# A change to a kernel

A Trainium2 kernel in raw Bass. Each change is traced through the code before it is run; then its result is given, and at the end why.

## The inputs

From the reference program:

~~~python
kernel_name = 'mk_adj_preln_d1_adj_512_03c6d8'
_drawn_inputs = setup_inputs
def setup_inputs(seed: int = 0):
    np.random.seed(seed)
    _w = jnp.asarray
    def _rec_inputs():
        import jax
        import jax.numpy as jnp
        _gk = jax.random.key(seed)
        x = 7.34e-05 + 1 * jax.random.normal(jax.random.fold_in(_gk, 1), (16, 1024, 512), jnp.float32)
        _w = (1.0 + jnp.arange(1024, dtype=jnp.float32)) ** -0.5
        _w = _w / _w.mean()
        _pij = jnp.clip(0.015625 * _w[:, None] * _w[None, :], 0.0, 1.0)
        _a = jax.random.uniform(jax.random.fold_in(_gk, 2), (1024, 1024)) < _pij
        _a = jnp.logical_or(_a, jnp.swapaxes(_a, -1, -2))
        _a = jnp.logical_or(_a, jnp.eye(1024, dtype=bool))
        _af = _a.astype(jnp.float32)
        adj = _af
        return x, adj
    x, adj = _rec_inputs()
    def _L0_gnn_setup():
        import jax, jax.numpy as jnp
        import numpy as np
        B, N, D, H = (16, 1025, 512, 8)
        LN_EPS = 1e-05
        def _make_mask(key, n):
            n_proto = n - 1
            adj = jax.random.bernoulli(key, 0.03, (n_proto, n_proto)).astype(jnp.float32)
            adj = jnp.clip(adj + adj.T + jnp.eye(n_proto, dtype=jnp.float32), 0.0, 1.0)
            mask = jnp.zeros((n, n), dtype=jnp.float32)
            mask = mask.at[0, :].set(1.0).at[:, 0].set(1.0)
            mask = mask.at[1:, 1:].set(adj)
            return mask
        key = jax.random.key(seed)
        ks = jax.random.split(key, 7)
        s = 1.0 / np.sqrt(D)
        return {'x': jax.random.normal(ks[0], (B, N, D), dtype=jnp.float32), 'w_qkv': jax.random.uniform(ks[1], (D, 3 * D), dtype=jnp.float32, minval=-s, maxval=s), 'w_proj': jax.random.uniform(ks[2], (D, D), dtype=jnp.float32, minval=-s, maxval=s), 'b_proj': jnp.zeros((D,), dtype=jnp.float32), 'ln_gamma': jnp.ones((D,), dtype=jnp.float32), 'ln_beta': jnp.zeros((D,), dtype=jnp.float32), 'attn_mask': _make_mask(ks[3], N)}
    _L0_gnn_all = _L0_gnn_setup()
    _L0_gnn_in = {k: v for k, v in _L0_gnn_all.items() if k in ('w_qkv', 'w_proj', 'b_proj', 'ln_gamma', 'ln_beta', )}
    del _L0_gnn_all
    return {
        "x": x,
        "adj": adj,
        "L0_gnn_w_qkv": _L0_gnn_in["w_qkv"],
        "L0_gnn_w_proj": _L0_gnn_in["w_proj"],
        "L0_gnn_b_proj": _L0_gnn_in["b_proj"],
        "L0_gnn_ln_gamma": _L0_gnn_in["ln_gamma"],
        "L0_gnn_ln_beta": _L0_gnn_in["ln_beta"],
    }
def setup_inputs(seed=0):
    import zlib
    import numpy as np
    out = dict(_drawn_inputs(seed))
    spreads = {'L0_gnn_b_proj': (0.0, 0.1), 'L0_gnn_ln_gamma': (1.0, 0.2), 'L0_gnn_ln_beta': (0.0, 0.1)}
    factors = {}
    for name, (base, spread) in spreads.items():
        noise = np.random.default_rng([zlib.crc32(name.encode()), seed]).standard_normal(out[name].shape)
        drawn = base * np.exp(spread * noise) if base else spread * noise
        out[name] = jnp.asarray(drawn.astype(out[name].dtype))
    for name, factor in factors.items():
        out[name] = (out[name] * factor).astype(out[name].dtype)
    return out
~~~

## The kernel

This version passes the check below. Parts that the changes do not touch are left out, as marked.

~~~python
from contextlib import ExitStack
import numpy as np
import concourse.bass as bass
from concourse import mybir
P = 128
B, N, D = 16, 1024, 512
HEADS = 8
HD = D // HEADS
TILES = N // P
KT = D // P
PAIRS = HEADS // 2
CHUNKS = TILES // 2
SLOTS = PAIRS * TILES
HALF = N // 2
RING = 4
F32 = mybir.dt.float32
F16 = mybir.dt.float16
BF16 = mybir.dt.bfloat16
I32 = mybir.dt.int32
ALU = mybir.AluOpType
ACT = mybir.ActivationFunctionType
AX_X = mybir.AxisListType.X
RMAX = bass.bass_isa.ReduceOp.max
EPS = 1e-5
ATT_LOG2_SCALE = 3
assert 4**ATT_LOG2_SCALE == HD
MASKED = -(2.0 ** 126)
HUGE = 3e38
# ... lines 29 to 31 left out
OUT_OF_PSUM = 2.0 ** (ATT_LOG2 - H_SCALE_LOG2)
P_SCALE = 2.0 ** 14
MANT = 23
SLOT = (
# ... lines 36 to 43 left out
)
assert len(SLOT) == SLOTS
FIRST = (
    (("qk", 0, 3), 0), (("v", 0, 1), 0), (("v", 0, 2), 0), (("v", 0, 3), 0), (("qk", 1, 0), 0),
    (("qk", 1, 1), 0), (("qk", 1, 2), 0), (("qk", 1, 3), 0), None, None, None,
)
HT_AT = {20 + t: t for t in range(TILES)}
STATS_AT = {12 + t: t for t in range(TILES)}
LOAD_AT = {22: (0, 0), 23: (1, 0), 24: (2, 0), 25: (3, 0), 2: (4, -1), 4: (5, -1), 5: (6, -1), 7: (7, -1)}
STORE_AT = {1: 0, 2: 1, 3: 2, 5: 3, 7: 4, 9: 5, 11: 6, 13: 7}
def unit_at(s, first, last):
    if first and s < len(FIRST):
        return FIRST[s]
    unit, of = SLOT[s]
    if last and (of > 0 or of == 0 and unit[0] == "proj"):
        return None
    return unit, of
def unit_before(s, first, last):
    if s:
        return unit_at(s - 1, first, last)
    if first:
        return None
    unit, of = SLOT[SLOTS - 1]
    return unit, of - 1
def build(nc, x, adj, w_qkv, w_proj, b_proj, gamma, beta, out):
    x_tiles = x.rearrange("b (t p) d -> (b t) p d", p=P)
    out_tiles = out.rearrange("b (t p) d -> (b t) p d", p=P)
    with ExitStack() as ctx:
        def sb(name, shape, dt):
            return ctx.enter_context(nc.sbuf_tensor(name, shape, dt))
        def psum(name, shape, dt):
            return ctx.enter_context(nc.psum_tensor(name, shape, dt))
        def sem(name):
            return ctx.enter_context(nc.semaphore(name))
# ... lines 78 to 82 left out
        bias_b = sb("bias_b", [P, D], F32)
        gamma_b = sb("gamma_b", [P, D], F32)
        beta_b = sb("beta_b", [P, D], F32)
        ident = sb("ident", [P, P], F32)
# ... lines 87 to 90 left out
        k_hi = sb("k_hi", [P, 2, N], F16)
        k_lo = sb("k_lo", [P, 2, N], F16)
        v = sb("v", [P, 2, 2, TILES, 2 * P], F16)
        probs_even = sb("probs_even", [P, 2, N], F32)
        pt = sb("pt", [P, 2, 2, 2, TILES, 2 * P], F16)
        ot_hi = sb("ot_hi", [P, PAIRS, N], F16)
        ot_lo = sb("ot_lo", [P, PAIRS, N], F16)
        xt = sb("xt", [P, RING, D], F32)
        o_t = sb("o_t", [P, 2, D], F32)
        norm_t = sb("norm_t", [P, D], F32)
        neg_max = sb("neg_max", [P, 2], F32)
        row_sum = sb("row_sum", [P, RING, 2], F32)
        inv_sum = sb("inv_sum", [P, 2, 2, 2], F32)
        inv_b = sb("inv_b", [P, 2, 2 * P], F32)
        o_f = sb("o_f", [P, 2, 2 * P], F32)
        x_st = sb("x_st", [P, 2, 6], F32)
        x_mv = sb("x_mv", [P, 2, 2], F32)
        x_aff = sb("x_aff", [P, 2, 4], F32)
        o_st = sb("o_st", [P, 2, 6], F32)
        o_mv = sb("o_mv", [P, 2, 2], F32)
        o_aff = sb("o_aff", [P, 2, 2], F32)
        minus_half = sb("minus_half", [P, 1], F32)
        minus_one = sb("minus_one", [P, 1], F32)
        eps = sb("eps", [P, 1], F32)
        w_stage = sb("w_stage", [P, KT, 3 * D], F32)
        x_next = w_stage[:].rearrange("p k n -> p (k n)")[:, 0:TILES * D].rearrange("p (t n) -> p t n", t=TILES)
        probs = (probs_even[:], w_stage[:].rearrange("p k n -> p (k n)")[:, TILES * D:].rearrange("p (h n) -> p h n", h=2))
        wo_stage = v[:, 1].rearrange("p e t n -> p (e t n)").bitcast(F32).rearrange("p (k n) -> p k n", k=KT)
# ... lines 119 to 132 left out
        inv_rows = nc.dram_tensor("inv_rows", (2, 2, 2 * P), F32).ap()
# ... lines 134 to 153 left out
        w_top_ready = sem("w_top_ready")
        w_max_ready = sem("w_max_ready")
        scale_ready = sem("scale_ready")
        w_high = sem("w_high")
        w_ready = sem("w_ready")
        mask_ready = sem("mask_ready")
        scores_ready = sem("scores_ready")
        masked = sem("masked")
        exp_ready = sem("exp_ready")
        inverted = sem("inverted")
        inv_out = sem("inv_out")
        inv_back = sem("inv_back")
        transposed = sem("transposed")
        pt_high = sem("pt_high")
        pt_ready = sem("pt_ready")
        heads_ready = sem("heads_ready")
        o_scaled = sem("o_scaled")
        ot_high = sem("ot_high")
        ot_ready = sem("ot_ready")
        done = {k: sem(f"{k}_done") for k in ("ht", "qk", "v", "proj")}
        high = {k: sem(f"{k}_high") for k in ("ht", "qk", "v")}
# ... lines 175 to 188 left out
        x_plus_o = sem("x_plus_o")
        o_gamma = sem("o_gamma")
        out_ready = sem("out_ready")
        carried = sem("carried")
        block = ctx.enter_context(nc.Block())
        def count(unit, b):
            if unit[0] in ("proj", "ht"):
                return b * TILES + unit[1] + 1
            if unit[0] == "qk":
                return (b * PAIRS + unit[1]) * 4 + unit[2] + 1
            return (b * 2 + unit[1]) * 4 + unit[2] + 1
        def since(eng, signal, n):
            if isinstance(n, int) and n <= 0:
                return
            eng.wait_ge(signal, n)
        def carry_wait():
            nc.vector.sem_inc(carried, 1)
        def ln_tile(t, first):
            return xt[:, t % RING, :] if first else x_next[:, t, :]
        def res_load(b, t):
            return 2 * (b + 1) + t // RING + 1
        def stores(b, t):
            return 2 * b + t // RING + 1
        def run(batch):
            for b in range(B):
                batch(b, b == 0, b == B - 1)
        @block.sync
        def _(sp):
            def load_x_next(b, half):
                tiles = slice(half * TILES // 2, (half + 1) * TILES // 2)
                x_rows = x[b].rearrange("(t p) d -> p t d", p=P)
                sp.dma_start(x_next[:, tiles, :], x_rows[:, tiles, :]).then_inc(x_next_loaded[half], 16)
            def load_res(b, t):
                r = t % RING
                if t >= RING:
                    sp.wait_ge(out_stored[r], 16 * stores(b, t - RING))
                elif isinstance(b, int) and b == 0:
                    sp.wait_ge(done["ht"], t + RING + 1)
                else:
                    sp.wait_ge(out_stored[r], 16 * stores(b - 1, t + RING))
                sp.dma_start(xt[:, r, :], x_tiles[b * TILES + t]).then_inc(x_loaded[r], 16)
            def store(b, t):
                r = t % RING
                sp.wait_ge(out_ready, b * TILES + t + 1)
                sp.dma_start(out_tiles[b * TILES + t], xt[:, r, :]).then_inc(out_stored[r], 16)
            def turn_sums(n):
                sp.wait_ge(inverted, n + 1)
                since(sp, inv_back, 32 * (n - 1))
                with nc.allow_non_contiguous_dma("one element for each row"):
                    sp.dma_start(inv_rows[n % 2].rearrange("h (s p) -> p (h s)", p=P),
                                 inv_sum[:, n % 2].rearrange("p h s -> p (h s)")).then_inc(inv_out, 16)
            def spread_sums(n):
                sp.wait_ge(inv_out, 16 * (n + 1))
                since(sp, o_scaled, n - 1)
                for h in range(2):
                    sp.dma_start(inv_b[h * HD:(h + 1) * HD, n % 2, :],
                                 inv_rows[n % 2, h:h + 1, :].broadcast_to([HD, 2 * P])).then_inc(inv_back, 16)
            def batch(b, first, last):
                if first:
                    sp.wait_ge(w_ready, KT)
                for s in range(SLOTS):
                    if s in STORE_AT and not first:
                        store(b - 1, STORE_AT[s])
                    if s in LOAD_AT:
                        t, of = LOAD_AT[s]
                        if not (first and of < 0 or last and of == 0):
                            load_res(b + of, t)
                    if s == 2:
                        if not first:
                            sp.wait_ge(done["ht"], count(("ht", TILES - 1), b))
                        for half in range(2):
                            load_x_next(b if last else b + 1, half)
                    n = (b * SLOTS + s) // 2 - 1
                    if n >= 0:
                        if s % 2 == 0:
                            turn_sums(n)
                        else:
                            spread_sums(n)
            for t in range(RING):
                sp.dma_start(xt[:, t, :], x_tiles[t]).then_inc(x_loaded[t], 16)
            w_rows = w_qkv.rearrange("(k p) n -> k p n", p=P)
            for k in range(KT):
                sp.dma_start(w_stage[:, k, :], w_rows[k]).then_inc(w_loaded[k], 16)
            for t in range(RING, TILES):
                sp.wait_ge(done["ht"], t - RING + 1)
                sp.dma_start(xt[:, t % RING, :], x_tiles[t]).then_inc(x_loaded[t % RING], 16)
            adj_rows = adj.rearrange("(t p) n -> p t n", p=P)
            for half in range(2):
                tiles = slice(half * TILES // 2, (half + 1) * TILES // 2)
                sp.dma_start(adj_stage[:, tiles, :], adj_rows[:, tiles, :]).then_inc(adj_loaded[half], 16)
            sp.dma_start(wo_stage, w_proj.rearrange("(k p) n -> p k n", p=P)).then_inc(w_out_loaded, 16)
            for row, tile, signal in ((b_proj, bias_b, bias_loaded), (gamma, gamma_b, gamma_loaded),
                                      (beta, beta_b, beta_loaded)):
                sp.dma_start(tile[:], row.rearrange("(a n) -> a n", a=1).broadcast_to([P, D])).then_inc(signal, 16)
            run(batch)
            turn_sums(B * SLOTS // 2 - 1)
            spread_sums(B * SLOTS // 2 - 1)
            for t in range(TILES):
                sp.wait_ge(out_ready, (B - 1) * TILES + t + 1)
                sp.dma_start(out_tiles[(B - 1) * TILES + t], x_next[:, t, :]).then_inc(out_stored[t % RING], 16)
            for r in range(RING):
                sp.wait_ge(out_stored[r], 16 * stores(B - 1, RING + r))
        @block.tensor
        def _(pe):
            def scores(b, s):
                w, j = s // TILES, s % TILES
                a, rows = w % 2, slice(j * P, (j + 1) * P)
                if j == 0:
                    pe.wait_ge(read["qk"], (b * PAIRS + w) * 4 + 3)
                if j == TILES // 2:
                    pe.wait_ge(read["qk"], (b * PAIRS + w) * 4 + 4)
                since(pe, exp_ready, 2 * (b * SLOTS + s))
                for n in range(2):
                    keys = slice(n * HALF, (n + 1) * HALF)
                    for i, (q, k) in enumerate(((q_lo, k_hi), (q_hi, k_lo), (q_hi, k_hi))):
                        for h in range(2):
                            part = slice(h * HD, (h + 1) * HD)
                            last = nc.tensor.matmul(ps_s[:, h, keys], q[part, a, rows], k[part, a, keys],
                                                    start=(i == 0), stop=(i == 2))
                last.then_inc(scores_ready, 1)
            def transposes(g, h):
                m = 2 * g + h
                pe.wait_ge(exp_ready, m + 1)
                for half in range(2):
                    since(pe, pt_ready, 2 * m - 1 + half)
                    for i in range(4):
                        t = half * 4 + i
                        last = nc.tensor.transpose(ps_t[:, half, i, :], probs[g % 2][:, h, t * P:(t + 1) * P], ident[:])
                    last.then_inc(transposed, 1)
            def values(b, w, c, part):
                n = (b * PAIRS + w) * CHUNKS + c
                if part == 0:
                    pe.wait_ge(pt_ready, 8 * (n + 1))
                    since(pe, o_scaled, n)
                if c == 0 and w % 2 == 0:
                    pe.wait_ge(read["v"], (b * 2 + w // 2) * 4 + 2 * part + 2)
# ... lines 325 to 333 left out
            def values_of(b, s, first):
                part = (s + 1) % 2
                n = s // 2 - 2 if part else (s - 3) // 2
                if n >= 0:
                    values(b, n // CHUNKS, n % CHUNKS, part)
                elif not first:
                    values(b - 1, PAIRS - 1, CHUNKS + n, part)
            def split_matmuls(dst, stationary, moving, tiles):
                for k in tiles:
                    for sa, mo in ((0, 1), (1, 0), (0, 0)):
                        last = nc.tensor.matmul(dst, stationary(k, sa), moving(k, mo), start=(k == 0 and mo == 1),
                                                stop=(k == KT - 1 and sa == mo))
                return last
# ... lines 347 to 376 left out
            def h_transposes(b, t, tile, bank):
                pe.wait_ge(h_ready, b * TILES + t + 1)
                for k in range(KT):
                    last = nc.tensor.transpose(bank[:, k * P:(k + 1) * P], tile[:, k * P:(k + 1) * P], ident[:])
                last.then_inc(done["ht"], 1)
            def batch(b, first, last):
                before = (("v", 0, 0), 0) if first else (SLOT[SLOTS - 1][0], b - 1)
                for s in range(SLOTS):
                    g = b * SLOTS + s
                    behind = s > 0 or not first
                    here = unit_at(s, first, last)
                    if first and s == SLOTS - 2:
                        pe.wait_ge(w_ready, KT + 1)
                    scores(b, s)
                    if behind:
                        transposes(g - 1, 0)
                    if here:
                        do(here[0], 0, 1, b + here[1], before, ps_f[:])
                    if behind:
                        transposes(g - 1, 1)
                    values_of(b, s, first)
                    if here:
                        before = (here[0], b + here[1])
                    if s in HT_AT and not last:
                        t = HT_AT[s]
                        pe.wait_ge(read[before[0][0]], count(*before))
                        h_transposes(b + 1, t, x_next[:, t, :], ps_f[:])
                        before = (("ht", t), b + 1)
            pe.wait_ge(ident_ready, 1)
            for t in range(TILES):
                if t >= len(spare):
                    pe.wait_ge(read["ht"], t - len(spare) + 1)
                h_transposes(0, t, xt[:, t % RING, :], spare[t % len(spare)])
            for k in range(KT):
                pe.wait_ge(w_ready, k + 1)
# ... lines 412 to 416 left out
            for h in range(2):
                transposes(B * SLOTS - 1, h)
            values(B - 1, PAIRS - 1, CHUNKS - 2, 1)
            for part in range(2):
                values(B - 1, PAIRS - 1, CHUNKS - 1, part)
            for t in range(TILES):
                n = t - len(spare)
                before = (("proj", n), B - 1) if n >= 0 else None
                do(("proj", t), 0, 1, B - 1, before, spare[t % len(spare)])
        @block.vector
        def _(dve):
            def invert_sums(n):
                dve.wait_ge(exp_ready, 4 * n + 4)
                since(dve, inv_out, 16 * (n - 1))
                nc.vector.reciprocal(inv_sum[:, n % 2].rearrange("p h s -> p s h"),
                                     row_sum[:, 2 * n % RING:2 * n % RING + 2, :]).then_inc(inverted, 1)
            def low_transposed(g, h, j, chunk):
                c, col = j // 2 % 2, j % 2 * P
                for half in range(2):
                    tiles = slice(half * 4, half * 4 + 4)
                    dve.wait_ge(pt_high, 2 * (2 * g + h) + half + 1)
                    nc.vector.scalar_tensor_tensor(
                        out=pt[:, c, 1, h, tiles, col:col + P], in0=ps_t[:, half, :, :], scalar=P_SCALE,
                        in1=pt[:, c, 0, h, tiles, col:col + P], op0=ALU.mult, op1=ALU.subtract).then_inc(pt_ready, 1)
            def mask_and_max(g, h, j, first_window):
                if first_window and h == 0:
                    dve.wait_ge(mask_ready, j + 1)
                dve.wait_ge(scores_ready, g + 1)
                carry_wait()
                nc.vector.tensor_tensor_reduce(ps_s[:, h, :], ps_s[:, h, :], mask[:, j, :], score_scale[:],
                                               HUGE, ALU.add, ALU.min, neg_max[:, h:h + 1]).then_inc(masked, 1)
            def scale_heads(n):
                dve.wait_ge(heads_ready, n + 1)
                dve.wait_ge(inv_back, 32 * (n + 1))
                since(dve, ot_ready, n - 1)
                nc.vector.scalar_tensor_tensor(out=o_f[:, n % 2, :], in0=ps_o[:], scalar=1.0 / P_SCALE,
                                               in1=inv_b[:, n % 2, :], op0=ALU.mult,
                                               op1=ALU.mult).then_inc(o_scaled, 1)
            def low_ht(b, t, bank):
                dve.wait_ge(high["ht"], b * TILES + t + 1)
                rows = slice(t * P, (t + 1) * P)
                nc.vector.scalar_tensor_tensor(
                    out=ht_lo[:, :, rows], in0=bank.rearrange("p (k n) -> p k n", k=KT),
                    scalar=2.0 ** H_SCALE_LOG2, in1=ht_hi[:, :, rows], op0=ALU.mult,
                    op1=ALU.subtract).then_inc(read["ht"], 1)
            def take(unit, b, bank):
                kind, n = unit[0], count(unit, b)
                dve.wait_ge(done[kind], n)
                if kind == "proj":
                    t = unit[1]
                    dve.wait_ge(x_plus_o, n)
                    nc.vector.scalar_tensor_tensor(
                        out=o_t[:, t % 2, :], in0=bank, scalar=proj_scale[:].bitcast(F32), in1=bias_b[:],
                        op0=ALU.mult, op1=ALU.add).then_inc(read[kind], 1)
                elif kind == "qk":
                    _, pair, i = unit
                    to, of = (q_lo, q_hi) if i % 2 else (k_lo, k_hi)
                    rows = slice(i // 2 * HALF, (i // 2 + 1) * HALF)
                    dve.wait_ge(high[kind], n)
                    nc.vector.scalar_tensor_tensor(
                        out=to[:, pair % 2, rows], in0=bank, scalar=OUT_OF_PSUM,
                        in1=of[:, pair % 2, rows], op0=ALU.mult, op1=ALU.subtract).then_inc(read[kind], 1)
                else:
                    _, half, i = unit
                    dve.wait_ge(high[kind], n)
                    tiles = slice(2 * i, 2 * i + 2)
                    nc.vector.scalar_tensor_tensor(
                        out=v[:, half, 1, tiles, :], in0=bank.rearrange("p (e n) -> p e n", e=2), scalar=OUT_OF_PSUM,
                        in1=v[:, half, 0, tiles, :], op0=ALU.mult, op1=ALU.subtract).then_inc(read[kind], 1)
            def o_statistics(t, n):
                dve.wait_ge(read["proj"], n)
                nc.vector.bn_stats(o_st[:, t % 2, :], o_t[:, t % 2, :]).then_inc(o_stats, 1)
                dve.wait_ge(o_stats, n)
                carry_wait()
                nc.vector.bn_aggr(o_mv[:, t % 2, :], o_st[:, t % 2, :]).then_inc(o_moments, 1)
            def standardise(b, t):
                n = b * TILES + t + 1
                dve.wait_ge(o_dev, n)
                since(dve, out_ready, n - 1)
                nc.vector.tensor_scalar(norm_t[:], o_t[:, t % 2, :], o_mv[:, t % 2, 0:1], o_aff[:, t % 2, 1:2],
                                        ALU.subtract, ALU.mult).then_inc(o_normed, 1)
            def x_statistics(b, t):
                n = b * TILES + t + 1
                first = isinstance(b, int) and b == 0
                if first:
                    dve.wait_ge(x_loaded[t % RING], 16 * (t // RING + 1))
                else:
                    dve.wait_ge(x_next_loaded[t // (TILES // 2)], 16 * b)
                since(dve, x_affine, n - 2)
                nc.vector.bn_stats(x_st[:, t % 2, :], ln_tile(t, first)).then_inc(x_stats, 1)
                dve.wait_ge(x_stats, n)
                carry_wait()
                nc.vector.bn_aggr(x_mv[:, t % 2, :], x_st[:, t % 2, :]).then_inc(x_moments, 1)
            def batch(b, first, last):
                for s in range(SLOTS):
                    g = b * SLOTS + s
                    here, prior = unit_at(s, first, last), unit_before(s, first, last)
                    behind = s > 0 or not first
                    j, chunk = (s - 1) % TILES, b * (SLOTS // 2) + (s - 1) // 2
                    if s % 2 and g >= 5:
                        scale_heads((g - 5) // 2)
                    mask_and_max(g, 0, s % TILES, first and s < TILES)
                    mask_and_max(g, 1, s % TILES, first and s < TILES)
                    if behind:
                        low_transposed(g - 1, 0, j, chunk)
                    if here:
                        take(here[0], b + here[1], ps_f[:])
                    if here and here[0][0] == "proj":
                        o_statistics(here[0][1], count(here[0], b + here[1]))
                    if prior and prior[0][0] == "proj":
                        standardise(b + prior[1], prior[0][1])
                    if s in STATS_AT and not last:
                        x_statistics(b + 1, STATS_AT[s])
                    if s % 2 == 0 and g >= 2:
                        invert_sums(g // 2 - 1)
                    if behind:
                        low_transposed(g - 1, 1, j, chunk)
                    if s in HT_AT and not last:
                        low_ht(b + 1, HT_AT[s], ps_f[:])
                    if first and s == 1:
                        largest_w_proj()
                        nc.vector.sem_inc(w_top_ready, 1)
                    if first and s == 4:
                        scale(1)
                    if first and s == 7:
                        low_w_proj()
            steps = [0]
            def prep(instruction):
                instruction.then_inc(w_prep, 1)
                steps[0] += 1
                dve.wait_ge(w_prep, steps[0])
            def largest_w_proj():
                dve.wait_ge(w_out_loaded, 16)
                prep(nc.vector.tensor_scalar(w_abs, wo_stage.rearrange("p k n -> p (k n)").bitcast(I32), 0x7FFFFFFF,
                                             None, ALU.bitwise_and))
                prep(nc.vector.tensor_reduce(w_top[:, 1:2], w_abs.bitcast(F32), AX_X, ALU.max))
            def scale(matrix):
                a = slice(matrix, matrix + 1)
                dve.wait_ge(w_max_ready, matrix + 1)
                prep(nc.vector.tensor_scalar(top_bits[:, a], w_all[:, a].bitcast(I32), 0x7F800000, None,
                                             ALU.bitwise_and))
                prep(nc.vector.tensor_scalar(clamped_bits[:, a], top_bits[:, a], float(80 << MANT), None, ALU.max))
                nc.vector.tensor_scalar(w_scale[:, a], clamped_bits[:, a], -1.0, float((254 + W_TOP_LOG2) << MANT),
                                        ALU.mult, ALU.add).then_inc(scale_ready, 1)
                dve.wait_ge(scale_ready, matrix + 1)
            def low_w_qkv(k):
                dve.wait_ge(w_high, k + 1)
                nc.vector.scalar_tensor_tensor(out=w_lo[:, k, :], in0=w_stage[:, k, :],
                                               scalar=w_scale[:, 0:1].bitcast(F32), in1=w_hi[:, k, :],
                                               op0=ALU.mult, op1=ALU.subtract).then_inc(w_ready, 1)
            def low_w_proj():
                dve.wait_ge(w_high, KT + 1)
                nc.vector.scalar_tensor_tensor(
                    out=wo_lo[:].rearrange("p k n -> p (k n)"), in0=wo_stage.rearrange("p k n -> p (k n)"),
                    scalar=w_scale[:, 1:2].bitcast(F32), in1=wo_hi[:].rearrange("p k n -> p (k n)"),
                    op0=ALU.mult, op1=ALU.subtract).then_inc(w_ready, 1)
                prep(nc.vector.tensor_scalar(product_bits[:, 1:2], clamped_bits[:, 0:1],
                                             -float((127 + 2 * W_TOP_LOG2 + ATT_LOG2) << MANT), None, ALU.add))
                prep(nc.vector.tensor_tensor(proj_scale[:], product_bits[:, 1:2], clamped_bits[:, 1:2], ALU.add))
            x_statistics(0, 0)
            x_statistics(0, 1)
# ... lines 578 to 590 left out
                low_w_qkv(k)
            prep(nc.vector.tensor_scalar(
                product_bits[:, 0:1], clamped_bits[:, 0:1], 2.0,
                -float((127 + 2 * (W_TOP_LOG2 + ATT_LOG2) + ATT_LOG2_SCALE) << MANT), ALU.mult, ALU.add))
            prep(nc.vector.tensor_scalar(score_scale[:], product_bits[:, 0:1].bitcast(F32), -1.0, None, ALU.mult))
            for i in range(3):
                take(("qk", 0, i), 0, spare_qk[i])
            take(("v", 0, 0), 0, ps_f[:])
            dve.wait_ge(bias_loaded, 16)
            run(batch)
            g = B * SLOTS - 1
            invert_sums(g // 2)
            for h in range(2):
                low_transposed(g, h, TILES - 1, g // 2)
            for n in (g // 2 - 1, g // 2):
                scale_heads(n)
            for t in range(TILES + 1):
                n = (B - 1) * TILES + t + 1
                if t < TILES:
                    if t >= 2:
                        dve.wait_ge(o_normed, n - 2)
                    take(("proj", t), B - 1, spare[t % len(spare)])
                    o_statistics(t, n)
                if t:
                    dve.wait_ge(o_dev, n - 1)
                    dve.wait_ge(x_plus_o, n - 1 + 2)
                    dve.wait_ge(o_normed, n - 1)
                    nc.vector.scalar_tensor_tensor(
                        out=x_next[:, t - 1, :], in0=norm_t[:], scalar=o_aff[:, (t - 1) % 2, 1:2],
                        in1=x_next[:, t - 1, :], op0=ALU.mult, op1=ALU.add).then_inc(out_ready, 1)
                if t < TILES:
                    dve.wait_ge(o_moments, n)
                    dve.wait_ge(out_ready, n - 1)
                    nc.vector.scalar_tensor_tensor(
                        out=norm_t[:], in0=o_t[:, t % 2, :], scalar=o_mv[:, t % 2, 0:1], in1=gamma_b[:],
                        op0=ALU.subtract, op1=ALU.mult).then_inc(o_normed, 1)
        @block.scalar
        def _(act):
            def high_ht(b, t, bank):
                act.wait_ge(done["ht"], b * TILES + t + 1)
                rows = slice(t * P, (t + 1) * P)
                nc.scalar.activation(ht_hi[:, :, rows], bank.rearrange("p (k n) -> p k n", k=KT),
                                     ACT.Copy, scale=2.0 ** H_SCALE_LOG2).then_inc(high["ht"], 1)
            def high_v(unit, b, bank):
                _, half, i = unit
                act.wait_ge(done["v"], count(unit, b))
                nc.scalar.activation(v[:, half, 0, 2 * i:2 * i + 2, :], bank.rearrange("p (e n) -> p e n", e=2),
                                     ACT.Copy, scale=OUT_OF_PSUM).then_inc(high["v"], 1)
            def high_qk(unit, b, bank):
                _, pair, i = unit
                to = q_hi if i % 2 else k_hi
                rows = slice(i // 2 * HALF, (i // 2 + 1) * HALF)
                act.wait_ge(done["qk"], count(unit, b))
                nc.scalar.activation(to[:, pair % 2, rows], bank, ACT.Copy, scale=OUT_OF_PSUM).then_inc(high["qk"], 1)
            def copy_transposed(g, h, j, chunk):
                if j % 2 == 0 and h == 0:
                    since(act, heads_ready, chunk - 1)
                    if isinstance(chunk, int) and chunk < 2:
                        act.wait_ge(mask_ready, TILES // 2 * (chunk + 1))
                c, col = j // 2 % 2, j % 2 * P
                for half in range(2):
                    act.wait_ge(transposed, 2 * (2 * g + h) + half + 1)
                    nc.scalar.activation(pt[:, c, 0, h, half * 4:half * 4 + 4, col:col + P], ps_t[:, half, :, :],
                                         ACT.Copy, scale=P_SCALE).then_inc(pt_high, 1)
            def high_heads(n):
                w, c = n // CHUNKS % PAIRS, n % CHUNKS
                act.wait_ge(o_scaled, n + 1)
                nc.scalar.activation(ot_hi[:, w, c * 2 * P:(c + 1) * 2 * P], o_f[:, n % 2, :],
                                     ACT.Copy).then_inc(ot_high, 1)
            def exponential(g, h):
                m = 2 * g + h
                act.wait_ge(masked, m + 1)
                since(act, transposed, 2 * (m - 4) + 2)
                nc.scalar.activation(probs[g % 2][:, h, :], ps_s[:, h, :], ACT.Exp,
                                     bias=neg_max[:, h:h + 1], scale=-1.0,
                                     accum_out=row_sum[:, g % RING, h:h + 1]).then_inc(exp_ready, 1)
            def relu_norm(b, t):
                act.wait_ge(x_affine, b * TILES + t + 1)
                tile = ln_tile(t, isinstance(b, int) and b == 0)
                nc.scalar.activation(tile, tile, ACT.Relu,
                                     bias=x_aff[:, t % 2, 3:4], scale=x_aff[:, t % 2, 1:2]).then_inc(h_ready, 1)
            def batch(b, first, last):
                for s in range(SLOTS):
                    g = b * SLOTS + s
                    behind = s > 0 or not first
                    j, chunk = (s - 1) % TILES, b * (SLOTS // 2) + (s - 1) // 2
                    if s % 2 and g >= 5:
                        high_heads((g - 5) // 2)
                    if behind:
                        copy_transposed(g - 1, 0, j, chunk)
                    exponential(g, 0)
                    here = unit_at(s, first, last)
                    if here and here[0][0] == "qk":
                        high_qk(here[0], b + here[1], ps_f[:])
                    if here and here[0][0] == "v":
                        high_v(here[0], b + here[1], ps_f[:])
                    exponential(g, 1)
                    if behind:
                        copy_transposed(g - 1, 1, j, chunk)
                    if s in HT_AT and not last:
                        high_ht(b + 1, HT_AT[s], ps_f[:])
                    if s - 1 in STATS_AT and not last:
                        relu_norm(b + 1, STATS_AT[s - 1])
                    if first and s == 6:
                        act.wait_ge(scale_ready, 2)
                        nc.scalar.activation(wo_hi[:], wo_stage, ACT.Copy,
                                             scale=w_scale[:, 1:2].bitcast(F32)).then_inc(w_high, 1)
# ... lines 698 to 720 left out
        def _(pool):
            def x_scale_and_shift(b, t):
                n, a = b * TILES + t + 1, t % 2
                pool.wait_ge(x_moments, n)
                since(pool, h_ready, n - 2)
                nc.gpsimd.tensor_tensor(x_aff[:, a, 0:1], x_mv[:, a, 1:2], eps[:], ALU.add).then_inc(x_var, 1)
                nc.gpsimd.tensor_tensor(x_aff[:, a, 2:3], x_mv[:, a, 0:1], minus_one[:], ALU.mult).then_inc(x_neg, 1)
                pool.wait_ge(x_var, n)
                nc.gpsimd.tensor_tensor(x_aff[:, a, 1:2], x_aff[:, a, 0:1], minus_half[:], ALU.pow).then_inc(x_dev, 1)
                pool.wait_ge(x_neg, n)
                pool.wait_ge(x_dev, n)
                nc.gpsimd.tensor_tensor(x_aff[:, a, 3:4], x_aff[:, a, 2:3], x_aff[:, a, 1:2],
                                        ALU.mult).then_inc(x_affine, 1)
            def add_beta(b, t):
                n, r = b * TILES + t + 1, t % RING
                pool.wait_ge(x_loaded[r], 16 * res_load(b, t))
                nc.gpsimd.tensor_tensor(xt[:, r, :], xt[:, r, :], beta_b[:], ALU.add).then_inc(x_plus_beta, 1)
            def reciprocal_deviation(b, t):
                n, a = b * TILES + t + 1, t % 2
                pool.wait_ge(o_moments, n)
                nc.gpsimd.tensor_tensor(o_aff[:, a, 0:1], o_mv[:, a, 1:2], eps[:], ALU.add).then_inc(o_var, 1)
                pool.wait_ge(o_var, n)
                nc.gpsimd.tensor_tensor(o_aff[:, a, 1:2], o_aff[:, a, 0:1], minus_half[:], ALU.pow).then_inc(o_dev, 1)
            def add_o(n, tile, a):
                pool.wait_ge(x_plus_beta, n)
                nc.gpsimd.tensor_tensor(tile, tile, o_t[:, a, :], ALU.add).then_inc(x_plus_o, 1)
            def low_heads(n):
                w, c = n // CHUNKS % PAIRS, n % CHUNKS
                rows = slice(c * 2 * P, (c + 1) * 2 * P)
                pool.wait_ge(ot_high, n + 1)
                nc.gpsimd.tensor_tensor(ot_lo[:, w, rows], o_f[:, n % 2, :], ot_hi[:, w, rows],
                                        ALU.subtract).then_inc(ot_ready, 1)
            def begin(b, t):
                add_beta(b, t)
                reciprocal_deviation(b, t)
                add_o(b * TILES + t + 1, xt[:, t % RING, :], t % 2)
            def finish(b, t):
                n, r = b * TILES + t + 1, t % RING
                pool.wait_ge(o_normed, n)
                nc.gpsimd.tensor_tensor(norm_t[:], norm_t[:], gamma_b[:], ALU.mult).then_inc(o_gamma, 1)
                pool.wait_ge(o_gamma, n)
                pool.wait_ge(x_plus_o, n + 2)
                nc.gpsimd.tensor_tensor(xt[:, r, :], xt[:, r, :], norm_t[:], ALU.add).then_inc(out_ready, 1)
            def batch(b, first, last):
                for s in range(SLOTS):
                    g = b * SLOTS + s
                    if s % 2 and g >= 5:
                        low_heads((g - 5) // 2)
                    prior = unit_before(s, first, last)
                    two_ago = unit_before(s - 1, first, last) if s else None if first else (SLOT[SLOTS - 2][0], -1)
                    if prior and prior[0][0] == "proj":
                        begin(b + prior[1], prior[0][1])
                    if two_ago and two_ago[0][0] == "proj":
                        finish(b + two_ago[1], two_ago[0][1])
                    if s in STATS_AT and not last:
                        x_scale_and_shift(b + 1, STATS_AT[s])
                if last:
                    for t in range(TILES):
                        pool.wait_ge(x_next_loaded[t // (TILES // 2)], 16 * B)
                        nc.gpsimd.tensor_tensor(x_next[:, t, :], x_next[:, t, :], beta_b[:],
                                                ALU.add).then_inc(x_plus_beta, 1)
            nc.gpsimd.memset(ident[:], 0.0).then_inc(zeroed, 1)
            for tile, value in ((minus_half, -0.5), (minus_one, -1.0), (eps, EPS)):
                nc.gpsimd.memset(tile[:], value).then_inc(consts_ready, 1)
            for a in range(2):
                nc.gpsimd.memset(o_t[:, a, :], 0.0).then_inc(x_plus_o, 1)
            pool.wait_ge(zeroed, 1)
            nc.gpsimd.affine_select(out=ident[:], in_=ident[:], compare_op=ALU.not_equal, fill=1.0, base=0,
                                    pattern=[[-1, P]], channel_multiplier=1).then_inc(ident_ready, 1)
            pool.wait_ge(consts_ready, 3)
            for t in range(KT + 2):
                x_scale_and_shift(0, t)
            pool.wait_ge(w_top_ready, 1)
            nc.gpsimd.partition_all_reduce(w_all[:, 0:1], w_top[:, 0:1], P, RMAX).then_inc(w_max_ready, 1)
            for t in range(KT + 2, TILES):
                x_scale_and_shift(0, t)
            for j in range(TILES):
                pool.wait_ge(adj_loaded[j // (TILES // 2)], 16)
                nc.gpsimd.tensor_scalar(mask[:, j, :], adj_stage[:, j, :], 0.0, MASKED, ALU.is_equal,
                                        ALU.mult).then_inc(mask_ready, 1)
            pool.wait_ge(w_top_ready, 2)
            nc.gpsimd.partition_all_reduce(w_all[:, 1:2], w_top[:, 1:2], P, RMAX).then_inc(w_max_ready, 1)
            pool.wait_ge(beta_loaded, 16)
            pool.wait_ge(gamma_loaded, 16)
            run(batch)
            for n in (B * SLOTS // 2 - 2, B * SLOTS // 2 - 1):
                low_heads(n)
            for t in range(TILES):
                reciprocal_deviation(B - 1, t)
                add_o((B - 1) * TILES + t + 1, x_next[:, t, :], t % 2)
INPUTS = ("x", "adj", "L0_gnn_w_qkv", "L0_gnn_w_proj", "L0_gnn_b_proj", "L0_gnn_ln_gamma", "L0_gnn_ln_beta")
def kernel(**inputs):
# ... lines 813 to 816 left out
    for name in INPUTS:
        a = np.ascontiguousarray(inputs[name])
        arrays[f"in_{name}"] = a
        args.append(nc.dram_tensor(f"in_{name}", a.shape, mybir.dt.from_np(a.dtype), kind="ExternalInput").ap())
    args.append(nc.dram_tensor("out", (B, N, D), F32, kind="ExternalOutput").ap())
# ... lines 822 to 825 left out
~~~

## The check

Each version is built for the chip and then run in the instruction-level simulator with its race detector on. The run must end, and the outputs must be finite and agree with the reference within bounds. A version can fail by a data race, a semaphore race, a deadlock, NaN or inf, wrong values, a read of memory that it has not written, or a refusal by the build. The simulator fills memory that was never written with NaN and refuses most reads of bytes that still belong to an earlier tile. The race detector takes semaphore waits and drains, with what follows from them, as order. Queue order serves between TensorE's matmuls and transposes, except in the row-tile case below; on another engine it does not order a compute instruction's write after an earlier compute instruction's read, whatever the distance. It also counts as data races, when nothing orders them, two engines on one PSUM bank and 32-partition quadrant, reads included; two matmuls from different row tiles of one tiling mode into one bank and quadrant; and two Pool instructions in which different Q7 cores both read or both write the same 16 partitions, the cores being counted from each operand's start partition. A wait on an engine's compute instruction covers its earlier compute instructions. Most reads of SBUF or PSUM bytes last written under another tensor's name are refused, padding included.

## Change 1, to the kernel above

~~~diff
--- before.py
+++ after.py
@@ -13,6 +13,7 @@
 SLOTS = PAIRS * TILES
 HALF = N // 2
 RING = 4
+BLOCK = 32
 F32 = mybir.dt.float32
 F16 = mybir.dt.float16
 BF16 = mybir.dt.bfloat16
@@ -97,10 +98,11 @@
         ot_lo = sb("ot_lo", [P, PAIRS, N], F16)
         xt = sb("xt", [P, RING, D], F32)
         o_t = sb("o_t", [P, 2, D], F32)
-        norm_t = sb("norm_t", [P, D], F32)
+        norm_t = sb("norm_t", [P, 2, D], F32)
         neg_max = sb("neg_max", [P, 2], F32)
         row_sum = sb("row_sum", [P, RING, 2], F32)
-        inv_sum = sb("inv_sum", [P, 2, 2, 2], F32)
+        inv_sum = sb("inv_sum", [P, 2, BLOCK], F32)
+        inv_turned = sb("inv_turned", [P, 2, BLOCK], F32)
         inv_b = sb("inv_b", [P, 2, 2 * P], F32)
         o_f = sb("o_f", [P, 2, 2 * P], F32)
         x_st = sb("x_st", [P, 2, 6], F32)
@@ -160,7 +162,9 @@
         scores_ready = sem("scores_ready")
         masked = sem("masked")
         exp_ready = sem("exp_ready")
+        sums_cleared = sem("sums_cleared")
         inverted = sem("inverted")
+        inv_in_rows = sem("inv_in_rows")
         inv_out = sem("inv_out")
         inv_back = sem("inv_back")
         transposed = sem("transposed")
@@ -231,14 +235,15 @@
                 r = t % RING
                 sp.wait_ge(out_ready, b * TILES + t + 1)
                 sp.dma_start(out_tiles[b * TILES + t], xt[:, r, :]).then_inc(out_stored[r], 16)
-            def turn_sums(n):
-                sp.wait_ge(inverted, n + 1)
+            def send_sums(n):
+                sp.wait_ge(inv_in_rows, n + 1)
                 since(sp, inv_back, 32 * (n - 1))
-                with nc.allow_non_contiguous_dma("one element for each row"):
-                    sp.dma_start(inv_rows[n % 2].rearrange("h (s p) -> p (h s)", p=P),
-                                 inv_sum[:, n % 2].rearrange("p h s -> p (h s)")).then_inc(inv_out, 16)
+                rows = inv_rows[n % 2].rearrange("h (s q) -> (h s) q", s=2)
+                for block in range(P // BLOCK):
+                    q = slice(block * BLOCK, (block + 1) * BLOCK)
+                    sp.dma_start(rows[:, q], inv_turned[block * BLOCK:block * BLOCK + 4, n % 2, :]).then_inc(inv_out, 16)
             def spread_sums(n):
-                sp.wait_ge(inv_out, 16 * (n + 1))
+                sp.wait_ge(inv_out, 16 * (P // BLOCK) * (n + 1))
                 since(sp, o_scaled, n - 1)
                 for h in range(2):
                     sp.dma_start(inv_b[h * HD:(h + 1) * HD, n % 2, :],
@@ -261,7 +266,7 @@
                     n = (b * SLOTS + s) // 2 - 1
                     if n >= 0:
                         if s % 2 == 0:
-                            turn_sums(n)
+                            send_sums(n)
                         else:
                             spread_sums(n)
             for t in range(RING):
@@ -281,7 +286,7 @@
                                       (beta, beta_b, beta_loaded)):
                 sp.dma_start(tile[:], row.rearrange("(a n) -> a n", a=1).broadcast_to([P, D])).then_inc(signal, 16)
             run(batch)
-            turn_sums(B * SLOTS // 2 - 1)
+            send_sums(B * SLOTS // 2 - 1)
             spread_sums(B * SLOTS // 2 - 1)
             for t in range(TILES):
                 sp.wait_ge(out_ready, (B - 1) * TILES + t + 1)
@@ -427,9 +432,12 @@
         def _(dve):
             def invert_sums(n):
                 dve.wait_ge(exp_ready, 4 * n + 4)
-                since(dve, inv_out, 16 * (n - 1))
-                nc.vector.reciprocal(inv_sum[:, n % 2].rearrange("p h s -> p s h"),
+                nc.vector.reciprocal(inv_sum[:, n % 2, 0:4].rearrange("p (h s) -> p s h", h=2),
                                      row_sum[:, 2 * n % RING:2 * n % RING + 2, :]).then_inc(inverted, 1)
+            def turn_sums(n):
+                dve.wait_ge(inverted, n + 1)
+                since(dve, inv_out, 16 * (P // BLOCK) * (n - 1))
+                nc.vector.transpose(inv_turned[:, n % 2, :], inv_sum[:, n % 2, :]).then_inc(inv_in_rows, 1)
             def low_transposed(g, h, j, chunk):
                 c, col = j // 2 % 2, j % 2 * P
                 for half in range(2):
@@ -492,8 +500,8 @@
             def standardise(b, t):
                 n = b * TILES + t + 1
                 dve.wait_ge(o_dev, n)
-                since(dve, out_ready, n - 1)
-                nc.vector.tensor_scalar(norm_t[:], o_t[:, t % 2, :], o_mv[:, t % 2, 0:1], o_aff[:, t % 2, 1:2],
+                since(dve, out_ready, n - 2)
+                nc.vector.tensor_scalar(norm_t[:, t % 2, :], o_t[:, t % 2, :], o_mv[:, t % 2, 0:1], o_aff[:, t % 2, 1:2],
                                         ALU.subtract, ALU.mult).then_inc(o_normed, 1)
             def x_statistics(b, t):
                 n = b * TILES + t + 1
@@ -516,9 +524,9 @@
                     if s % 2 and g >= 5:
                         scale_heads((g - 5) // 2)
                     mask_and_max(g, 0, s % TILES, first and s < TILES)
-                    mask_and_max(g, 1, s % TILES, first and s < TILES)
                     if behind:
                         low_transposed(g - 1, 0, j, chunk)
+                    mask_and_max(g, 1, s % TILES, first and s < TILES)
                     if here:
                         take(here[0], b + here[1], ps_f[:])
                     if here and here[0][0] == "proj":
@@ -531,6 +539,8 @@
                         invert_sums(g // 2 - 1)
                     if behind:
                         low_transposed(g - 1, 1, j, chunk)
+                    if s % 2 == 0 and g >= 2:
+                        turn_sums(g // 2 - 1)
                     if s in HT_AT and not last:
                         low_ht(b + 1, HT_AT[s], ps_f[:])
                     if first and s == 1:
@@ -597,9 +607,11 @@
                 take(("qk", 0, i), 0, spare_qk[i])
             take(("v", 0, 0), 0, ps_f[:])
             dve.wait_ge(bias_loaded, 16)
+            dve.wait_ge(sums_cleared, 1)
             run(batch)
             g = B * SLOTS - 1
             invert_sums(g // 2)
+            turn_sums(g // 2)
             for h in range(2):
                 low_transposed(g, h, TILES - 1, g // 2)
             for n in (g // 2 - 1, g // 2):
@@ -616,13 +628,13 @@
                     dve.wait_ge(x_plus_o, n - 1 + 2)
                     dve.wait_ge(o_normed, n - 1)
                     nc.vector.scalar_tensor_tensor(
-                        out=x_next[:, t - 1, :], in0=norm_t[:], scalar=o_aff[:, (t - 1) % 2, 1:2],
+                        out=x_next[:, t - 1, :], in0=norm_t[:, (t - 1) % 2, :], scalar=o_aff[:, (t - 1) % 2, 1:2],
                         in1=x_next[:, t - 1, :], op0=ALU.mult, op1=ALU.add).then_inc(out_ready, 1)
                 if t < TILES:
                     dve.wait_ge(o_moments, n)
                     dve.wait_ge(out_ready, n - 1)
                     nc.vector.scalar_tensor_tensor(
-                        out=norm_t[:], in0=o_t[:, t % 2, :], scalar=o_mv[:, t % 2, 0:1], in1=gamma_b[:],
+                        out=norm_t[:, t % 2, :], in0=o_t[:, t % 2, :], scalar=o_mv[:, t % 2, 0:1], in1=gamma_b[:],
                         op0=ALU.subtract, op1=ALU.mult).then_inc(o_normed, 1)
         @block.scalar
         def _(act):
@@ -757,10 +769,10 @@
             def finish(b, t):
                 n, r = b * TILES + t + 1, t % RING
                 pool.wait_ge(o_normed, n)
-                nc.gpsimd.tensor_tensor(norm_t[:], norm_t[:], gamma_b[:], ALU.mult).then_inc(o_gamma, 1)
+                nc.gpsimd.tensor_tensor(norm_t[:, t % 2, :], norm_t[:, t % 2, :], gamma_b[:], ALU.mult).then_inc(o_gamma, 1)
                 pool.wait_ge(o_gamma, n)
                 pool.wait_ge(x_plus_o, n + 2)
-                nc.gpsimd.tensor_tensor(xt[:, r, :], xt[:, r, :], norm_t[:], ALU.add).then_inc(out_ready, 1)
+                nc.gpsimd.tensor_tensor(xt[:, r, :], xt[:, r, :], norm_t[:, t % 2, :], ALU.add).then_inc(out_ready, 1)
             def batch(b, first, last):
                 for s in range(SLOTS):
                     g = b * SLOTS + s
@@ -784,6 +796,7 @@
                 nc.gpsimd.memset(tile[:], value).then_inc(consts_ready, 1)
             for a in range(2):
                 nc.gpsimd.memset(o_t[:, a, :], 0.0).then_inc(x_plus_o, 1)
+            nc.gpsimd.memset(inv_sum[:], 0.0).then_inc(sums_cleared, 1)
             pool.wait_ge(zeroed, 1)
             nc.gpsimd.affine_select(out=ident[:], in_=ident[:], compare_op=ALU.not_equal, fill=1.0, base=0,
                                     pattern=[[-1, P]], channel_multiplier=1).then_inc(ident_ready, 1)
~~~

### Trace

1. Inventory.
- `BLOCK = 32`: a constant.
- `norm_t` becomes [P, 2, D]. `inv_sum` becomes [P, 2, 32]. `inv_turned` [P, 2, 32] is new.
- Semaphores `sums_cleared` and `inv_in_rows` are new.
- SP: `turn_sums` becomes `send_sums`, four DMAs of [4, 32] each adding 16 to `inv_out`. `spread_sums` waits for 64*(n+1). Both call sites are renamed.
- DVE: `invert_sums` loses its `inv_out` wait and writes columns 0:4. A new `turn_sums` transposes 32x32 blocks.
- DVE: `standardise` waits for `out_ready` n-2 and writes `norm_t[:, t % 2]`.
- DVE batch: `low_transposed(g-1, 0)` moves before `mask_and_max(g, 1)`. `turn_sums` is placed after `low_transposed(g-1, 1)`, with a `sums_cleared` wait before `run`. The tail gets `turn_sums` and `norm_t` halves.
- Pool: `finish` uses `norm_t[:, t % 2]`. A memset of `inv_sum` is added.

2. Space. Growth is 2048 + 224 + 256 = 2528 bytes per partition. The large printed tensors, with w_stage 24576, pt 32768, v 16384, ot 16384, k 8192, probs_even 8192, xt 8192, o_t 4096, norm_t 4096, inv_b and o_f 4096, biases and ident 6656, come to 133632. The declarations at lines 78 to 82 and 87 to 90 are left out. Natural shapes for them (q 8192, ht 16384, w 24576, wo 8192, a 2-byte mask 16384) give 207360 plus under 1 KiB of small tensors. The Trainium skill's SBUF page gives about 208 KiB usable, 212992 bytes. That would fit, but the total rests on unseen declarations.

3. Does the layout agree? Reciprocal writes through `inv_sum[:, n % 2, 0:4].rearrange("p (h s) -> p s h", h=2)`, so column 2h+s holds head h, slot s. The input `row_sum[:, 2n%4 : +2, :]` is [P, s, h], a match. The Trainium skill's VectorE page says the DVE transpose works on independent 32x32 blocks, so partition 32*block + c, column q of `inv_turned` holds row 32*block + q, column c. `rows` is (h s) by q with strides 256 and 128, which merge to one stride of 128. Block 3 sends partitions 96:100 to `rows[:, 96:128]`, shape [4, 32] on both sides. `spread_sums` then reads s*128 + q in order. Values are right.

4. Are all transposed columns written? Transpose reads 32 columns and reciprocal fills four. `nc.gpsimd.memset(inv_sum[:], 0.0)` fills both halves under the same name, and `dve.wait_ge(sums_cleared, 1)` precedes the first reciprocal. Pool reaches that memset before any of its waits, so it cannot stall.

5. Reciprocal(n) overwrites a half that transpose(n-2) read, on one engine, and queue order does not serve. What orders it? Take n=2 at g=6. `turn_sums(1)` at g=4 waited for `inverted` 2, set by reciprocal(1), which is queued after transpose(0). A wait covers earlier instructions, so transpose(0) is finished. For n=255 after `run`, `turn_sums(254)` at g=510 waited for 255, set behind transpose(253). The read after write within one n closes on `dve.wait_ge(inverted, n + 1)`.

6. `inv_turned` reuse: transpose(n) needs the DMAs of send(n-2). `since(dve, inv_out, 16 * 4 * (n - 1))` is 64 at n=2, the full sum of send(0)'s four. Could send(1) fill that count early? SP passes `spread_sums(0)`, waiting for 64, before issuing send(1). For n=3 the target is 128, and send(2) follows the wait for 128. No mixture is possible. DRAM `inv_rows` reuse keeps the `inv_back` 32*(n-1) wait, with spread increments unchanged.

7. Cycle check: DVE at g=2n+2 waits for send(n-2), issued at SP slot 2n-2, the same target as before and later in the slot. SP's send(n) waits for `inv_in_rows` n+1 at the end of that DVE slot. Its result is needed by `scale_heads(n)` at g=2n+5. No loop forms.

8. `norm_t`: tile t has n = 8b+t+1. `out_ready` n-2 is reached by finish of tile t-2, the last reader of that half. With eight tiles, parity continues across batches. Pool's in-place multiply on the half follows `o_normed` n.

9. The weaker wait could expose `o_t`: `take(proj t)` overwrites what `standardise(t-2)` read on DVE. Formerly `standardise(t-1)` waited for finish(t-2), which implied it where `standardise(t-1)` comes before `take(proj t)` on DVE. Suppose projections sit in adjacent slots: standardise(t-2) runs in slot S+1, take(t) in S+2 with index g. Does `x_plus_o` n help? It orders only Pool's add. `masked` of slot S+1 was set too early to cover it. But PE, before that projection, runs `transposes(g-1, 0)` with `since(pe, pt_ready, 2*m-1+half)`, m=2(g-1). Values 2m-1 and 2m come from `low_transposed(g-2, 1)`, which DVE queues in slot S+1 after standardise(t-2). Then `done["proj"]`, waited for by take, carries that order. Closed even at the tightest spacing.

10. Also `o_mv[t%2]` and `o_st[t%2]` are written after that take, so they inherit it. `o_aff[:, a]` is written by Pool after `o_moments` n, later on DVE than standardise(t-2). Closed.

11. The swap: does `low_transposed(g-1, 0)` ahead of `mask_and_max(g, 1)` block? It needs `pt_high` from `copy_transposed(g-1, 0)`, which ACT runs before `exponential(g, 0)`, and PE's `transposes(g-1, 0)`, whose waits are `exp_ready` 2g-1 and the previous slot's `pt_ready`. Nothing there needs masked(g, 1). For banks, head 1 of `ps_s` occupies banks apart from head 0, so ACT's exponential(g, 0) may overlap the DVE work. `neg_max[:, 1]` is safe because scores(g) waited for `exp_ready` 2g.

12. Row sums: exponential(2n+4, 0) overwrites the slot reciprocal(n) read. It waits for masked(2n+4, 0), queued after reciprocal(n) at slot 2n+2. The swap leaves that intact.

13. Tail: the write to `norm_t[:, t % 2]` pairs with the read `[(t - 1) % 2]` one trip later. `out_ready` n-1 and `o_normed` n-1 remain. At t=0 that is 120, all of Pool's finishes.

14. Operand legality: the fp32 transpose of [128, 32] is SBUF to SBUF, with both dimensions multiples of 32 and the same start quadrant. The printed code puts `carry_wait()` before `bn_aggr` and `tensor_tensor_reduce` but not before this transpose. The Trainium skill does not say whether a transpose can carry a wait, so a small doubt remains.

15. Weighing: no fault was found. The riskiest new access is the overwrite of `o_t` after the loosened `out_ready` wait, closed by `since(pe, pt_ready, 2 * m - 1 + half)`. Next is `inv_sum` reuse, closed by `dve.wait_ge(inverted, n + 1)`. Residual risk lies in unseen space and the transpose builder. The forecast is a pass.

Verdict before the run: it passes the check (chance of passing: 83 in 100).

### Result

The version failed with a semaphore race.

~~~text
SemaphoreRace: SP (I-91) increments semaphore 138:inv_back from 32 to 48 and is not ordered after DVE (I-43773)'s wait for it >= 32, which can be met by SP (I-83) (incremented it to 16), SP (I-84) (incremented it to 32) and also by SP (I-84) (incremented it to 32) and this update: on hardware the wait may pass after either.
~~~

## Trying a fix

SP (I-83) and (I-84) are the two DMAs of `spread_sums(0)`, which take `inv_back` to 16 and 32. DVE (I-43773) is the wait in `scale_heads(0)`. SP (I-91) is the first DMA of `spread_sums(1)`, whose `since(sp, o_scaled, n - 1)` is empty at n=1. Before the change its `inv_out` wait covered a [128, 4] DMA, which by the Trainium skill's DMA page spreads over 16 engines, each landing its increment behind that engine's earlier writes. The [4, 32] DMAs in `send_sums` use four engines, so `inv_out` 128 says nothing of `spread_sums(0)` on the other twelve. An increment of I-91 can then replace one of I-84. `spread_sums(n)` must follow the increments counted by 32*n. A wait there serves all n; waiting on `o_scaled` n would needlessly demand the consumer's progress.

~~~diff
--- before.py
+++ after.py
@@ -245,4 +245,5 @@
             def spread_sums(n):
                 sp.wait_ge(inv_out, 16 * (P // BLOCK) * (n + 1))
+                since(sp, inv_back, 32 * n)
                 since(sp, o_scaled, n - 1)
                 for h in range(2):
~~~

Both DMAs of `spread_sums(n)` now start after all increments up to 32*n, so neither can stand in for one that `scale_heads(n - 1)` counts. The wait needs only DMAs already issued on SP, hence adds no cycle and no space. `inv_out` is safe already: each `send_sums` follows the full wait in the previous `spread_sums`. A second fault may be hidden, in the unseen space, the transpose or the loosened `out_ready` order, but the recount finds none. Chance of passing: 85 in 100.

The patched version passed the check.

The pass confirms that the added wait closes the race; it was not run on a chip. The patch cures the fault and also makes the `inv_back` wait in `send_sums` sound. It gives up the overlap of one `spread_sums` with the next. The try speaks of replacing an increment of I-84. The case that the message names is the other one: its second set is I-84 and the update, so the increment left out there is I-83's.

## Why change 1 failed

The rule is in the Trainium skill's DMA page: a completion increment is strongly ordered behind earlier writes of its own engine alone. The old `turn_sums` DMA ran on all 16 engines, so waiting for it also proved the previous `spread_sums` complete; nothing else did. A chip is exposed too (not run): the page warns of two in-flight DMAs sharing a semaphore, and `scale_heads(0)` could read head 0 of `inv_b` before it lands.

The trace in hindsight. Step 6 went wrong. It asked whether increments could mix for `inv_out` only, and passed `inv_back` with "with spread increments unchanged". The increments were unchanged, but the ordering that had held them apart was not. Its reliance on the `inv_back` wait for the reuse of `inv_rows` fails with it: at n = 2 `send_sums` waits for 32, which one DMA of `spread_sums(0)` and one of `spread_sums(1)` could supply. In the patched version `spread_sums(1)` waits for 32 first, and that guard is sound again. Step 15 ranked `o_t` and `inv_sum` as the riskiest accesses and left `inv_back` out.

Running n = 1 would have shown the gap: `send_sums(1)` has no `inv_back` wait, `spread_sums(1)` waits only for `inv_out` 128, and `scale_heads(0)` waits for `inv_back` 32. The slice `inv_turned[block * BLOCK:block * BLOCK + 4, n % 2, :]` has four partitions where `inv_sum[:, n % 2]` had 128. Step 7 looked at the same chain, from send to spread to `scale_heads`, only for a cycle.

The `inv_out` part of step 6 holds: `send_sums(1)` comes after the wait for 64.

To carry over. When a change makes a DMA run on fewer engines, as a narrower slice can, or drops a wait on it, check every semaphore shared by DMAs issued before and after it, since the wait on that DMA may have been what proved the earlier ones complete.
